# A change to a kernel

A Trainium2 kernel in raw Bass. Each change is traced through the code before it is run; then its result is given, and at the end why.

## The inputs

From the reference program:

~~~python
kernel_name = 'mk_lm_tower_d1_tok_ids768_r4_acb811'
~~~

The reference program's inputs, by name, type and shape:

~~~text
x: int32 [64, 128]
itok_BS_0_1003: int32 [64, 128]
itok_BS_0_5: int32 [64, 128]
mask_BS_i1_0: int32 [64, 128]
L0_tok_problem_table: float32 [12504, 192]
L0_tok_skill_table: float32 [254, 192]
L0_tok_correct_table: float32 [6, 192]
L0_tok_segment_table: float32 [3, 192]
L0_tok_pe: float32 [128, 192]
L0_tok_combine_w: float32 [1, 5]
L0_tok_combine_b: float32 [1]
L0_attn_qkv_w: float32 [2304, 192]
L0_attn_qkv_b: float32 [2304]
L0_attn_proj_w: float32 [192, 768]
L0_attn_proj_b: float32 [192]
L0_ffn_ln1_g: float32 [192]
L0_ffn_ln1_b: float32 [192]
L0_ffn_qkv_w: float32 [192, 576]
L0_ffn_qkv_b: float32 [576]
L0_ffn_proj_w: float32 [192, 192]
L0_ffn_proj_b: float32 [192]
L0_ffn_ln2_g: float32 [192]
L0_ffn_ln2_b: float32 [192]
L0_ffn_gate_w: float32 [192, 8]
L0_ffn_w1: float32 [8, 192, 768]
L0_ffn_b1: float32 [8, 768]
L0_ffn_w2: float32 [8, 768, 192]
L0_ffn_b2: float32 [8, 192]
~~~

## The kernel

This version passes the check below. Parts that the changes do not touch are left out, as marked.

~~~python
from contextlib import ExitStack, contextmanager
import numpy as np
import concourse.bass as bass
from concourse import mybir
F32 = mybir.dt.float32
F16 = mybir.dt.float16
I32 = mybir.dt.int32
U32 = mybir.dt.uint32
ALU = mybir.AluOpType
ACT = mybir.ActivationFunctionType
AX = mybir.AxisListType.X
P = 128
D = 192
DB = D - P
HEADS = 12
HALF = 384
# ... lines 17 to 23 stand in the diff
GROUP = 4
def wait(eng, sem, value):
    if not (isinstance(value, int) and value <= 0):
        eng.wait_ge(sem, value)
def waits_apart(eng, over, *waits):
    waits = [(sem, value if isinstance(value, int) else eng.to_reg(value)) for sem, value in waits]
    eng.wait_ge(*over)
    for sem, value in waits:
        wait(eng, sem, value)
def pipeline(eng, n_seq, turn, alone=1, unroll=2):
    def one_turn(t, place):
        def run(step, behind, *args):
            s = t - behind
            if not isinstance(t, int) or 0 <= s < n_seq:
                step(s, (place - behind) % unroll, *args)
# ... lines 39 to 60 left out
def build(nc, A, out):
    n_seq = A["x"].shape[1]
    S_ALL = n_seq * D
    with ExitStack() as whole:
        def sb(name, shape, dt, ctx=whole):
            return ctx.enter_context(nc.sbuf_tensor(name, shape, dt))
        def sem(name):
            return whole.enter_context(nc.semaphore(name))
# ... lines 69 to 74 left out
        pairs = [whole.enter_context(nc.psum_tensor(f"banks{i}", [P, 2, 512], F32)) for i in range(4)]
# ... lines 76 to 89 left out
def phases(nc, A, out, h_all, ident, ident16, ones_rows, neg_low, half_pow, pairs, sb, sem, n_seq):
    psum = [pairs[i // 2][:, i % 2, :] for i in range(8)]
    with ExitStack() as later:
# ... lines 93 to 95 left out
        given = SecondWeights(kept, sem, n_seq)
# ... lines 97 to 106 left out
def first_attention(nc, A, h_all, ident, ident16, ones_rows, neg_low, half_pow, pairs, given, route, sb, sem, n_seq):
# ... lines 108 to 111 left out
    SCALE = float(HD) ** -0.5 / W2
# ... lines 113 to 128 left out
    rows = [[sb(f"{n}_rows{u}", [P, D], F32) for u in range(2)] for n in ("problem", "skill", "pair")]
# ... lines 130 to 167 left out
    bank_w = [pairs[2][:, u, :] for u in range(2)]
# ... lines 169 to 182 left out
    weights_ready = sem("a_weights_ready")
# ... lines 184 to 225 left out
    with block:
        @block.sync
        def _(sp):
# ... lines 229 to 235 left out
            for m in range(sizes[3]):
                at = n_corr * m
                sp.dma_start(corr_rows[at + 1:at + n_corr, :], tables[2][1:n_corr, :]).then_inc(loaded, 16)
                if m > 0:
                    sp.dma_start(seg_rows[at:at + n_corr, :], tables[3][m, :].partition_broadcast(n_corr)).then_inc(loaded, 16)
# ... lines 241 to 293 left out
        def _(act):
# ... lines 295 to 309 left out
            def take_qk(s, u, j):
                act.wait_ge(part_filled[j], s + 1)
                wait(act, scores_filled[j // 2], s - 1)
                dst, scale = ((q, -SCALE), (k, 1.0))[j % 2]
                nc.scalar.activation(dst[u][:, HALF * (j // 2):HALF * (j // 2 + 1)], bank_w[j % 2][:, 0:HALF], ACT.Copy,
                                     scale=scale).then_inc(qk_ready[j], 1)
# ... lines 316 to 355 left out
        def _(dve):
# ... lines 357 to 454 left out
            def ot_low(t, u, j):
                dve.wait_ge(ot_hi_ready[j], t + 1)
                c = slice(3 * j, 3 * j + 3)
                nc.vector.tensor_tensor(ot_lo[:, c, :].rearrange("p c k -> p (c k)"), bank_o[j][:, 0:HALF],
                                        ot_hi[:, c, :].rearrange("p c k -> p (c k)"), ALU.subtract).then_inc(ot_lo_ready[j], 1)
            def add_output(t, u):
                dve.wait_ge(out_filled, t + 1)
                dve.wait_ge(bias_added, t + 1)
                nc.vector.scalar_tensor_tensor(h_all[:, seq(t)], bank_o[0][:, 0:D], 1.0 / W2, h_all[:, seq(t)],
                                               ALU.mult, ALU.add).then_inc(h_ready, 1)
# ... lines 465 to 468 left out
            dve.wait_ge(weights_ready, 1)
            to_lo(w_qk.a_lo[:], stage[:, 0, :], w_qk.a_hi[:]).then_inc(split_step, 1)
            dve.wait_ge(weights_ready, 2)
            to_lo(w_qk.b_lo[0:DB, :], stage[0:DB, 1, :], w_qk.b_hi[0:DB, :]).then_inc(split_step, 1)
            dve.wait_ge(weights_ready, 5)
# ... lines 474 to 477 left out
            nc.vector.tensor_tensor(bias_out[:], bank_o[0][:, 0:D], bias_out[:], ALU.add).then_inc(split_step, 1)
            dve.wait_ge(weights_ready, 7)
# ... lines 480 to 506 left out
        def _(pe):
# ... lines 508 to 516 left out
            def transpose_y(s, u):
# ... lines 518 to 521 left out
                nc.tensor.transpose(bank_w[0][:, P:2 * P], y[u][:, P:2 * P], ident[:]).then_inc(xt_filled, 1)
# ... lines 523 to 609 left out
class SecondWeights:
# ... lines 611 to 618 left out
        self.norm1 = sb("u_norm1", [P, 4], F32)
        self.norm2 = sb("u_norm2", [P, 4], F32)
        self.bv = sb("u_bv_col", [P, 2], F32)
        self.expert_no = sb("u_expert_no", [P, N_EXP], F32)
        self.token_rows = sb("u_token_rows", [P, n_seq], F32)
        self.loaded = sem("b_loaded")
    def load(self, nc, sp, A, route):
# ... lines 626 to 643 left out
        sp.dma_start(self.expert_no[:], A["expert_no"].partition_broadcast(P)).then_inc(done, 16)
# ... lines 645 to 647 left out
def second_attention(nc, A, h_all, ident, ident16, ones_rows, half_pow, pairs, given, route, mix, table, sb, sem, n_seq):
# ... lines 649 to 652 left out
    SCALE = float(HD) ** -0.5 / (W_SCALE * W_SCALE)
# ... lines 654 to 656 left out
    w_p = given.wp
    w_g = Split(sb, "u_g", N_EXP)
    gain1 = sb("u_gain1", [P, 2], F32)
# ... lines 660 to 662 left out
    bg_hi = sb("u_bg_hi", [33, N_EXP], F16)
    bqk_hi = sb("u_bqk_hi", [97, QK], F16)
    bv = sb("u_bv", [P, 2], F32)
    def ring(name, shape, dt, n=2):
# ... lines 667 to 675 stand in the diff
    xt = ring("u_xt", [P, 4, P], F16)
    q = ring("u_q", [P, CH * P], F32)
    k = ring("u_k", [P, CH * P], F32)
    v_hi = ring("u_v_hi", [P, HEADS, VW], F16)
    v_lo = ring("u_v_lo", [P, HEADS, HD], F16)
    low = ring("u_low", [P, 2, 3], F32)
    prob = ring("u_prob", [P, 2, 3, P], F32)
    pt_hi = ring("u_pt_hi", [P, 2, HALF], F16)
    pt_lo = ring("u_pt_lo", [P, 2, HALF], F16)
# ... lines 685 to 687 left out
    x1 = ring("u_x1_", [P, D], F32)
    stats2 = ring("u_stats2_", [P, 6], F32)
    moments2 = ring("u_moments2_", [P, 2], F32)
    var_eps = ring("u_var_eps", [P, 1], F32)
    rstd2 = ring("u_rstd2_", [P, 1], F32)
    z2 = ring("u_z2_", [P, D], F32)
# ... lines 694 to 708 stand in the diff
    all_ones = sb("u_all_ones", [P, P], F16)
    counted = ring("u_counted", [P, 2, N_EXP], F32)
    place = ring("u_place", [P, N_EXP], F32)
    picked_place = sb("u_picked_place", [P, N_EXP], F32)
    slot_f = ring("u_slot_f", [P, 2], F32)
    slot_now = ring("u_slot_now", [P, 2], I32)
    bank_st = pairs[0:2]
# ... lines 716 to 721 stand in the diff
    hi_ready = sem("b_hi_ready")
    bias_made = sem("b_bias_made")
    bv_made = sem("b_bv_made")
# ... lines 725 to 727 left out
    weights_ready = sem("b_weights_ready")
    consts_ready = sem("b_consts_ready")
    stats1_ready = sem("b_stats1_ready")
# ... lines 731 to 737 stand in the diff
    z_lo_ready = sem("b_z_lo_ready")
    xt_filled = sem("b_xt_filled")
    xt_ready = sem("b_xt_ready")
# ... lines 741 to 759 left out
    x1_ready = sem("b_x1_ready")
    h_ready = sem("b_h_ready")
    stats2_ready = sem("b_stats2_ready")
    moments2_ready = sem("b_moments2_ready")
    eps2_ready = sem("b_eps2_ready")
    rstd2_ready = sem("b_rstd2_ready")
# ... lines 766 to 777 stand in the diff
    e2_ready = sem("b_e2_ready")
    den_ready = sem("b_den_ready")
    gate_ready = sem("b_gate_ready")
    marked = sem("b_marked")
    atf_ready = sem("b_atf_ready")
    picked_ready = sem("b_picked_ready")
# ... lines 784 to 788 left out
    slot_ready = sem("b_slot_ready")
    slot_now_ready = sem("b_slot_now_ready")
    queued = [sem(f"b_queued{u}") for u in range(4)]
# ... lines 792 to 797 stand in the diff
    def capped(t, more):
        return n_seq if isinstance(t, int) and t + more >= n_seq else t + more + 1
    block = nc.Block()
    with block:
        @block.sync
        def _(sp):
# ... lines 804 to 806 left out
            for a in range(TILE // P):
                sp.dma_start(route.total[route.tokens + a * P:route.tokens + (a + 1) * P, :], mix.padding[:, a, 0:D]).then_inc(mix.total_set, 16)
            with sp.Fori(0, n_seq) as t:
                sp.wait_ge(h_ready, t + 1)
                sp.dma_start(route.total[bass.ds(P * t, P), :], h_all[:, seq(t)]).then_inc(mix.total_set, 16)
            table.pad_queues(sp, route, mix)
            for e in range(mix.EARLY):
                sp.wait_ge(mix.lo_ready, 3 * e + 3)
                sp.wait_ge(mix.folded, N_EXP)
                mix.load(sp, A, mix.STAGES + e)
# ... lines 817 to 834 stand in the diff
            def add_x1(t, u):
                pool.wait_ge(x1_ready, t + 1)
                nc.gpsimd.tensor_tensor(h_all[:, seq(t)], h_all[:, seq(t)], x1[u % 2][:], ALU.add).then_inc(h_ready, 1)
            def gap_of(t, u):
                pool.wait_ge(top_ready, t + 1)
# ... lines 840 to 854 stand in the diff
                wait(pool, count_filled, t - 1)
                nc.gpsimd.tensor_tensor(picked_any[u % 2][:], picked[u % 2][:, 0, :], picked[u % 2][:, 1, :], ALU.add).then_inc(any_ready, 1)
            def places(t, u):
                pool.wait_ge(count_out, t + 1)
# ... lines 859 to 893 stand in the diff
                pool.wait_ge(queued[u], 8 * n_seq)
        @block.scalar
        def _(act):
            act.wait_ge(given.loaded, given.LOADS)
            act.wait_ge(gain_ready, 4)
            for w, st, gain in ((w_qk, given.qk, gain1), (w_v, given.v, gain1), (w_g, given.g, gain2)):
                for i, dst in enumerate((w.a_hi, w.b_hi)):
                    nc.scalar.activation(dst[:], st[:, i, :], ACT.Copy, scale=gain[:, i:i + 1]).then_inc(hi_ready, 1)
            def z_high(s, u):
                act.wait_ge(z_ready, s + 1)
# ... lines 904 to 906 left out
            def z2_high(t, u):
                act.wait_ge(z2_ready, t + 1)
                wait(act, queued[u], 8 * (t - u))
# ... lines 910 to 913 left out
            def take_xt(s, u):
# ... lines 915 to 918 left out
                nc.scalar.copy(xt[u % 2][:].rearrange("p c k -> p (c k)"), bank_w[0].bitcast(F16)[:, 0:4 * P]).then_inc(xt_ready, 1)
            def take_q(s, u):
# ... lines 921 to 923 left out
                nc.scalar.activation(q[u % 2][:], bank_w[0][:, 0:HALF], ACT.Copy, scale=-SCALE).then_inc(q_ready, 1)
            def take_k(s, u):
# ... lines 926 to 928 left out
                nc.scalar.activation(k[u % 2][:], bank_w[1][:, 0:HALF], ACT.Copy, scale=1.0).then_inc(k_ready, 1)
            def v_high(s, u):
# ... lines 931 to 933 left out
                nc.scalar.copy(v_hi[u % 2][:, :, 0:HD], bank_w[0][:, 0:D].rearrange("p (h d) -> p h d", d=HD)).then_inc(v_hi_ready, 1)
# ... lines 935 to 950 left out
            def take_xm(t, u):
                act.wait_ge(xm_filled, t + 1)
                wait(act, logits_filled, t)
                nc.scalar.copy(xm[:].rearrange("p k t -> p (k t)"), bank_w[1].bitcast(F16)[:, 0:3 * P]).then_inc(xm_ready, 1)
            def counts(t, u):
                act.wait_ge(count_filled, t + 1)
                wait(act, running_ready, t - 1)
# ... lines 958 to 965 stand in the diff
                run(second_exp, 6)
                run(take_ot, 4)
                run(take_xm, 5)
# ... lines 969 to 980 left out
            pipeline(act, n_seq, turn, AHEAD + 2, 4)
# ... lines 982 to 985 left out
        def _(dve):
# ... lines 987 to 989 left out
            ones = [(o_norm[:, D:D + 1], 1.0)] + [(v_hi[u][:, :, HD:VW], W_SCALE) for u in range(2)]
            ones += [(parts[u][:, NB - 1, i:i + 1], 1.0) for u in range(2) for i in (0, 32)]
            for dst, value in zeros:
                nc.vector.memset(dst, value).then_inc(zeroed, 1)
            dve.wait_ge(zeroed, len(zeros))
            for dst, value in ones:
# ... lines 996 to 1002 stand in the diff
            nc.vector.tensor_tensor(bv[:, 0:1], bank_e[:, 0:1], given.bv[:, 0:1], ALU.add).then_inc(bv_ready, 1)
            nc.vector.tensor_tensor(bv[0:DB, 1:2], bank_e[0:DB, 1:2], given.bv[0:DB, 1:2], ALU.add).then_inc(bv_ready, 1)
            dve.wait_ge(bias_made, 1)
            for r in (64, 96):
                for i in range(2):
                    c = slice(i * HALF, (i + 1) * HALF)
                    nc.vector.tensor_tensor(given.qk_b[r:r + 1, c], bank_w[i][r:r + 1, 0:HALF], given.qk_b[r:r + 1, c], ALU.add
                                            ).then_inc(split_step, 1)
            for r in (0, 32):
                nc.vector.tensor_scalar(bg[r:r + 1, :], bank_o[r:r + 1, 0:N_EXP], W_SCALE, None, ALU.mult).then_inc(split_step, 1)
            dve.wait_ge(split_step, 6)
            for r in (64, 96):
                nc.vector.tensor_scalar(bqk_hi[r:r + 1, :], given.qk_b[r:r + 1, :], W_SCALE, None, ALU.mult).then_inc(split_step, 1)
# ... lines 1016 to 1019 left out
            nc.vector.scalar_tensor_tensor(w_qk.b_lo[96:97, :], given.qk_b[96:97, :], W_SCALE, bqk_hi[96:97, :], ALU.mult,
                                           ALU.subtract).then_inc(split_step, 1)
            nc.vector.tensor_copy(bias_g[0:1, :], bg_hi[0:1, :]).then_inc(split_step, 1)
            nc.vector.tensor_tensor(bias_g[32:33, :], bg[32:33, :], bg_hi[32:33, :], ALU.subtract).then_inc(split_step, 1)
            n_hi = 0
            for w, st, gain in ((w_qk, given.qk, gain1), (w_v, given.v, gain1), (w_g, given.g, gain2)):
                for i, (lo, hi, n) in enumerate(((w.a_lo, w.a_hi, P), (w.b_lo, w.b_hi, P if w is w_g else DB))):
                    n_hi += 1
                    dve.wait_ge(hi_ready, n_hi)
                    nc.vector.scalar_tensor_tensor(lo[0:n, :], st[0:n, i, :], gain[0:n, i:i + 1], hi[0:n, :],
                                                   ALU.mult, ALU.subtract).then_inc(split_step, 1)
            dve.wait_ge(out_bias_made, 1)
            nc.vector.tensor_tensor(w_p[64:65, 1, :], bank_o[64:65, 0:D], given.p_b[64:65, :], ALU.add).then_inc(split_step, 1)
            nc.vector.tensor_scalar(tokens[:], given.token_rows[:], 0.5, -float(TILE), ALU.mult, ALU.add).then_inc(tokens_ready, 1)
            dve.wait_ge(zeroed, len(zeros) + len(ones))
            dve.wait_ge(mix.consts_loaded, mix.CONSTS)
            nc.vector.tensor_scalar(mix.padding[:, :, D], mix.rest[:], 0.5, float(route.tokens), ALU.mult, ALU.add).then_inc(tokens_ready, 1)
            dve.wait_ge(split_step, 21)
            nc.vector.memset(stats1[0][:], 0.0).then_inc(weights_ready, 1)
            dve.wait_ge(weights_ready, 1)
            def first_stats(s, u):
                waits_apart(dve, (weights_ready, 1), (moments1_ready, s - 1))
                nc.vector.bn_stats(stats1[u % 2][:], h_all[:, seq(s)]).then_inc(stats1_ready, 1)
            def first_moments(s, u):
                waits_apart(dve, (weights_ready, 1), (stats1_ready, s + 1), (z_ready, s - 1), (scale1_ready, s - 1))
                nc.vector.bn_aggr(moments1[u % 2][:], stats1[u % 2][:]).then_inc(moments1_ready, 1)
            def make_z(s, u):
                dve.wait_ge(scale1_ready, s + 1)
                wait(dve, x1_ready, s - 3)
                wait(dve, z_lo_ready, s - 3)
                nc.vector.tensor_scalar(z[u][:], h_all[:, seq(s)], moments1[u % 2][:, 0:1], scale1[u % 2][:, 1:2],
                                        ALU.subtract, ALU.mult).then_inc(z_ready, 1)
            def z_low(s, u):
                dve.wait_ge(z_hi_ready, s + 1)
                hi, lo = hi_lo(u)
                nc.vector.tensor_tensor(lo, z[u][:], hi, ALU.subtract).then_inc(z_lo_ready, 1)
            def v_low(s, u):
                dve.wait_ge(v_hi_ready, s + 1)
                nc.vector.tensor_tensor(v_lo[u % 2][:], bank_w[0][:, 0:D].rearrange("p (h d) -> p h d", d=HD),
                                        v_hi[u % 2][:, :, 0:HD], ALU.subtract).then_inc(v_lo_ready, 1)
# ... lines 1060 to 1065 left out
            def pt_low(t, u, j):
                dve.wait_ge(pt_hi_ready[j], t + 1)
                nc.vector.tensor_tensor(pt_lo[j][:], bank_st[j][:, :, 0:HALF], pt_hi[j][:], ALU.subtract).then_inc(pt_lo_ready[j], 1)
            o_view = bank_o[:, 0:HEADS * VW].rearrange("p (h d) -> p h d", d=VW)
            def row_sums(t, u):
# ... lines 1071 to 1073 left out
                nc.vector.reciprocal(recip[:], o_view[:, :, HD]).then_inc(recip_ready, 1)
# ... lines 1075 to 1079 left out
            def make_x1(t, u):
                dve.wait_ge(out_filled, t + 1)
                dve.wait_ge(undo_ready, t + 1)
                wait(dve, h_ready, t - 1)
                nc.vector.scalar_tensor_tensor(x1[u % 2][:], z[u][:], undo[u][:, 0:1], bank_e[:, 0:D], ALU.mult, ALU.add
                                               ).then_inc(x1_ready, 1)
            def second_stats(t, u):
                waits_apart(dve, (weights_ready, 1), (x1_ready, t + 1), (moments2_ready, t - 1))
                nc.vector.bn_stats(stats2[u % 2][:], x1[u % 2][:]).then_inc(stats2_ready, 1)
            def second_moments(t, u):
                waits_apart(dve, (weights_ready, 1), (stats2_ready, t + 1), (z2_ready, t - 1))
                nc.vector.bn_aggr(moments2[u % 2][:], stats2[u % 2][:]).then_inc(moments2_ready, 1)
            def make_z2(t, u):
                w = u % 2
                dve.wait_ge(rstd2_ready, t + 1)
                wait(dve, z2_lo_ready, t - 1)
                nc.vector.tensor_scalar(z2[w][:], x1[w][:], moments2[w][:, 0:1], rstd2[w][:, 0:1],
                                        ALU.subtract, ALU.mult).then_inc(z2_ready, 1)
            def z2_low(t, u):
                dve.wait_ge(z2_hi_ready, t + 1)
                row = rows[u][:, 0:D].bitcast(F16)
# ... lines 1101 to 1127 stand in the diff
                wait(dve, slot_now_ready, t - 1)
                for i in range(2):
                    wait(dve, slot_ready, 2 * t + i)
                    nc.vector.tensor_tensor_reduce(picked_place[:], picked[w][:, i, :], place[w][:], 1.0, 0.0, ALU.mult, ALU.add,
# ... lines 1132 to 1143 stand in the diff
                run(normalise, 7)
                run(make_z2, 8)
                run(pt_low, 6, 1)
                run(pt_low, 6, 0)
# ... lines 1148 to 1154 left out
            pipeline(dve, n_seq, turn, AHEAD + 2, 4)
            dve.wait_ge(running_ready, n_seq)
            dve.wait_ge(mix.folded, N_EXP)
            nc.vector.tensor_tensor(mix.b1[:], bank_e[:, 2 * P:2 * P + N_EXP * HC], mix.b1_raw[:], ALU.add)
# ... lines 1159 to 1162 left out
        def _(pe):
            def mm(dst, lhsT, rhs, start, stop):
                return nc.tensor.matmul(dst, lhsT, rhs, start=start, stop=stop)
            pe.wait_ge(given.loaded, given.LOADS)
            ln1_b, ln2_b = given.norm1, given.norm2
            for c, m in ((0, P), (1, DB)):
                d = slice(c * P, c * P + m)
                mm(bank_e[0:m, c:c + 1], given.v[:, 0, d], ln1_b[:, 1:2], True, False)
                last = mm(bank_e[0:m, c:c + 1], given.v[0:DB, 1, d], ln1_b[0:DB, 3:4], False, True)
            last.then_inc(bv_made, 1)
            for r in (64, 96):
                for i in range(2):
                    c = slice(i * HALF, (i + 1) * HALF)
                    mm(bank_w[i][r:r + 1, 0:HALF], ln1_b[:, 1:2], given.qk[:, 0, c], True, False)
                    mm(bank_w[i][r:r + 1, 0:HALF], ln1_b[0:DB, 3:4], given.qk[0:DB, 1, c], False, True)
            for r in (0, 32):
                mm(bank_o[r:r + 1, 0:N_EXP], ln2_b[:, 1:2], given.g[:, 0, :], True, False)
                last = mm(bank_o[r:r + 1, 0:N_EXP], ln2_b[0:DB, 3:4], given.g[0:DB, 1, :], False, True)
            last.then_inc(bias_made, 1)
            pe.wait_ge(bv_ready, 2)
            pe.wait_ge(split_step, 6)
# ... lines 1184 to 1190 stand in the diff
                dst = bank_w[0].bitcast(F16)
                x = parts[u % 2]
                for i, b in ((0, 0), (1, 3)):
                    nc.tensor.transpose(dst[:, i * P:(i + 1) * P], x[:, b:b + 2, :].rearrange("p c k -> p (c k)"), ident16[:])
                for i, b in ((2, 2), (3, 2), (2, 5), (3, 6)):
                    r = slice(0, DB) if b == 2 else slice(DB, P)
# ... lines 1197 to 1200 left out
            def project(s, u, i):
                if i == 0:
                    pe.wait_ge(xt_ready, s + 1)
# ... lines 1204 to 1210 stand in the diff
                    col = slice((CH * i + c) * P, (CH * i + c + 1) * P)
                    dst = bank_w[i][:, c * P:(c + 1) * P]
                    for n, (x_part, w_part) in enumerate(w_qk.passes(*first, col, c_)):
                        last = mm(dst, w_part, x_part, n == 0, n == 4)
                last.then_inc((q_filled, k_filled)[i], 1)
            def project_v(s, u):
                pe.wait_ge(q_ready, s + 1)
                first, c_ = x_parts(u)
                for n, (x_part, w_part) in enumerate(w_v.passes(*first, slice(0, D), c_)):
                    last = mm(bank_w[0][:, 0:D], x_part, w_part, n == 0, n == 4)
# ... lines 1221 to 1254 left out
            def fold(t, u):
                if isinstance(t, int) and FOLD_AT <= t < FOLD_AT + N_EXP:
                    wait(pe, x1_ready, t)
                    mix.fold(nc, pe, bank_e, given.norm2, t - FOLD_AT)
            def transpose_o(t, u):
                pe.wait_ge(o_ready, t + 1)
                wait(pe, x1_ready, t)
                transpose_x(bank_e, o_norm).then_inc(ot_filled, 1)
            def project_out(t, u):
                pe.wait_ge(ot_ready, t + 1)
                mm(bank_e[:, 0:D], ot[:, 0:P], w_p[:, 0, :], True, False)
                mm(bank_e[:, 0:D], ot[:, P:2 * P], w_p[:, 1, :], False, True).then_inc(out_filled, 1)
# ... lines 1267 to 1273 stand in the diff
                    last = nc.tensor.transpose(dst[:, k * P:(k + 1) * P], rows[u][:, k * DB:(k + 1) * DB].bitcast(F16), ident16[:])
                last.then_inc(xm_filled, 1)
            def gate_logits(t, u):
                pe.wait_ge(xm_ready, t + 1)
                for n, (x_part, w_part) in enumerate(w_g.passes(xm[:, 0, :], xm[:, 1, :], xm[:, 2, :], slice(0, N_EXP))):
                    mm(bank_w[1][:, LOGITS], x_part, w_part, n == 0, False)
# ... lines 1280 to 1286 stand in the diff
                mm(bank_w[1][:, at0 + N_EXP:at0 + 2 * N_EXP], all_ones[:], picked_any[u % 2][:], True, True).then_inc(count_filled, 1)
            def turn(run):
                run(project_v, 1)
# ... lines 1290 to 1306 left out
            pe.wait_ge(x1_ready, n_seq)
# ... lines 1308 to 1310 left out
        self.tokens = n_seq * P
# ... lines 1312 to 1316 left out
class Mixture:
    STAGES = 5
    EARLY = 2
    AHEAD = N_EXP - STAGES
# ... lines 1321 to 1371 left out
    CONSTS = 16 * 6
    def split_high(self, nc, act, e):
        act.wait_ge(self.raw_loaded[e % self.STAGES], self.loads(e))
        u, c = e % self.STAGES, slice(e * HID, (e + 1) * HID)
        nc.scalar.activation(self.w1.a_hi[:, c], self.raw1[u][:, 0, :], ACT.Copy, scale=self.gain[:, 0:1]).then_inc(self.hi_ready, 1)
        nc.scalar.activation(self.w1.b_hi[:, c], self.raw1[u][:, 1, :], ACT.Copy, scale=self.gain[:, 1:2]).then_inc(self.hi_ready, 1)
        nc.scalar.activation(self.w2_hi[:, e * HC:(e + 1) * HC, :], self.raw2[u][:], ACT.Copy, scale=W_SCALE).then_inc(self.hi_ready, 1)
    def split_low(self, nc, dve, e):
        u, c, cc = e % self.STAGES, slice(e * HID, (e + 1) * HID), slice(e * HC, (e + 1) * HC)
        dve.wait_ge(self.hi_ready, 3 * e + 3)
        nc.vector.scalar_tensor_tensor(self.w1.a_lo[:, c], self.raw1[u][:, 0, :], self.gain[:, 0:1], self.w1.a_hi[:, c],
                                       ALU.mult, ALU.subtract).then_inc(self.lo_ready, 1)
        nc.vector.scalar_tensor_tensor(self.w1.b_lo[:, c], self.raw1[u][:, 1, :], self.gain[:, 1:2], self.w1.b_hi[:, c],
                                       ALU.mult, ALU.subtract).then_inc(self.lo_ready, 1)
        nc.vector.scalar_tensor_tensor(self.w2_lo[:, cc, :], self.raw2[u][:], W_SCALE, self.w2_hi[:, cc, :],
                                       ALU.mult, ALU.subtract).then_inc(self.lo_ready, 1)
# ... lines 1388 to 1396 left out
class TileTable:
# ... lines 1398 to 1431 left out
    def make(self, nc, dve, route, mix, bank, spread_out):
# ... lines 1433 to 1445 left out
        nc.vector.tensor_scalar(self.first_start[:], mix.start[:], 1.0 - TILE, None, ALU.add).then_inc(self.prepared, 1)
# ... lines 1447 to 1473 left out
    def spread(self, nc, pe, bank, spread_out, ident):
# ... lines 1475 to 1478 left out
def experts(nc, A, ident, ident16, half_pow, psum, route, mix, table, out, sb, sem):
# ... lines 1480 to 1482 left out
    META = D
    def ring(name, shape, dt, n=2):
        return [sb(f"{name}{u}", shape, dt) for u in range(n)]
# ... lines 1486 to 1488 left out
    is_first = sb("is_first", [P, A2], F32)
    more = sb("more", [P, A2], F32)
    gate = ring("gate", [P, A2], F32, 4)
# ... lines 1492 to 1502 left out
    more_ready = sem("c_more_ready")
    dest_ready = sem("c_dest_ready")
    meta_ready = sem("c_meta_ready")
# ... lines 1506 to 1526 left out
    with block:
        @block.sync
        def _(sp):
            sp.wait_ge(table_ready, 3)
            def load(j, u):
# ... lines 1532 to 1535 left out
                wait(sp, meta_ready, j - 1)
# ... lines 1537 to 1552 left out
        def _(pool):
            def targets(j, u):
                waits_apart(pool, (table_ready, 3), (x_loaded[u % 2], 8 * (j - u % 2) + 16), (y_stored, 32 * (j - 3)))
                nc.gpsimd.tensor_copy(dest[u][:], x_rows[u % 2][:, :, META]).then_inc(dest_ready, 1)
            def scatter(j, u):
                waits_apart(pool, (table_ready, 3), (dest_ready, j + 1), (y_ready, j + 1), (y_stored, 32 * j))
                for a in range(A2):
                    nc.gpsimd.indirect_dma_start(
                        out=route.total, out_offset=bass.IndirectOffsetOnAxis(ap=dest[u][:, a:a + 1].bitcast(U32), axis=0),
                        in_=y_out[u % 2][:, a, :], in_offset=None, compute_op=ALU.add).then_inc(y_stored, 16)
# ... lines 1563 to 1568 left out
        def _(act):
# ... lines 1570 to 1584 left out
            def gelu(j, u, c):
# ... lines 1586 to 1588 left out
                nc.scalar.activation(hf[c][:], bank_h[(HC * u + c) % DEPTH][:, 0:TILE], ACT.Gelu,
                                     bias=mix.b1[:, bass.ds(expert[u] * HC + c, 1)], scale=1.0 / W_SCALE).then_inc(gelu_ready, 1)
# ... lines 1591 to 1609 left out
            act.dma_start(out_rows[HALF_OUT:route.tokens, :].rearrange("(p k) d -> p (k d)", p=P),
                          route.total[HALF_OUT:route.tokens, :].rearrange("(p k) d -> p (k d)", p=P)).then_inc(out_stored, 16)
            act.wait_ge(out_stored, 32)
        @block.vector
        def _(dve):
# ... lines 1615 to 1619 left out
            def h_low(j, u, c):
                dve.wait_ge(h_hi_ready, j * HC + c + 1)
                nc.vector.tensor_tensor(h_lo[c][:], hf[c][:], h_hi[c][:], ALU.subtract).then_inc(h_lo_ready, 1)
            def gates_of(j, u):
                x = x_rows[u % 2]
                waits_apart(dve, (table_ready, 3), (x_loaded[u % 2], 8 * (j - u % 2) + 16))
# ... lines 1626 to 1634 stand in the diff
                nc.vector.scalar_tensor_tensor(y_sum[:], bank_y[u % 2][:, 0:A2 * D].rearrange("p (a d) -> p a d", d=D), 1.0 / W_SCALE,
                                               mix.b2[:, bass.ds(expert[u], 1), :].to_broadcast([P, A2, D]), ALU.mult, ALU.add
                                               ).then_inc(y_sum_ready, 1)
            def gate_y(j, u):
                dve.wait_ge(y_sum_ready, j + 1)
                dve.wait_ge(meta_ready, j + 1)
                wait(dve, y_stored, 32 * (j - 1))
                nc.vector.tensor_tensor(y_out[u % 2][:], y_sum[:], gate[u][:].unsqueeze(2).to_broadcast([P, A2, D]), ALU.mult
# ... lines 1643 to 1746 left out
~~~

## The check

Each version is built for the chip and then run in the instruction-level simulator with its race detector on. The run must end, and the outputs must be finite and agree with the reference within bounds. A version can fail by a data race, a semaphore race, a deadlock, NaN or inf, wrong values, a read of memory that it has not written, or a refusal by the build. The simulator fills memory that was never written with NaN and refuses most reads of bytes that still belong to an earlier tile.

## Change 1, to the kernel above

~~~diff
--- before.py
+++ after.py
@@ -17,7 +17,7 @@
 W_SCALE = 64.0
 LN_EPS = 1e-5
 N_EXP = 8
-ROW = D + 4
+ROW = D + 5
 HID = 768
 HC = HID // P
 TILE = 256
@@ -667,9 +667,8 @@
         return [sb(f"{name}{u}", shape, dt) for u in range(n)]
     stats1 = ring("u_stats1_", [P, 6], F32)
     moments1 = ring("u_moments1_", [P, 2], F32)
-    spread = ring("u_spread", [P, 2], F32)
-    scale1 = ring("u_scale1_", [P, 2], F32)
-    back = ring("u_back", [P, 1], F32)
+    spread = ring("u_spread", [P, 3], F32)
+    scale1 = ring("u_scale1_", [P, 3], F32)
     undo = ring("u_undo", [P, 1], F32, 4)
     z = ring("u_z", [P, D], F32, 4)
     parts = ring("u_parts", [P, NB, DB], F16)
@@ -694,15 +693,12 @@
     rows = ring("u_rows", [P, ROW], F32, 4)
     xm = sb("u_xm", [P, 3, P], F16)
     tokens = sb("u_tokens", [P, n_seq], F32)
-    first_gate = sb("u_first_gate", [P, 1], F32)
-    logits = sb("u_logits", [P, N_EXP], F32)
     top = sb("u_top", [P, 8], F32)
     at = sb("u_at", [P, 8], U32)
-    atf = sb("u_atf", [P, 2], F32)
     gap = sb("u_gap", [P, 1], F32)
-    e2 = sb("u_e2", [P, 1], F32)
     den = sb("u_den", [P, 1], F32)
-    both_pow = sb("u_both_pow", [P, 2], F32)
+    offset = sb("u_offset", [P, 3], F32)
+    powers = sb("u_powers", [P, 3], F32)
     picked = ring("u_picked", [P, 2, N_EXP], F32)
     picked_any = ring("u_picked_any", [P, N_EXP], F16)
     before = sb("u_before", [P, P], F16)
@@ -716,6 +712,7 @@
     bank_w = [pairs[2][:, u, :] for u in range(2)]
     bank_o, bank_e = (pairs[3][:, u, :] for u in range(2))
     LOGITS = slice(2 * P, 2 * P + N_EXP)
+    NUMBERS, FIRST, SECOND = slice(D + 1, D + 3), slice(D + 3, D + 4), slice(D + 4, D + 5)
     COUNTS = slice(2 * P + 2 * N_EXP, 2 * P + 4 * N_EXP)
     zeroed = sem("b_zeroed")
     gain_ready = sem("b_gain_ready")
@@ -731,7 +728,6 @@
     moments1_ready = sem("b_moments1_ready")
     spread_ready = sem("b_spread_ready")
     scale1_ready = sem("b_scale1_ready")
-    back_ready = sem("b_back_ready")
     undo_ready = sem("b_undo_ready")
     z_ready = sem("b_z_ready")
     z_hi_ready = sem("b_z_hi_ready")
@@ -766,12 +762,10 @@
     z2_ready = sem("b_z2_ready")
     z2_hi_ready = sem("b_z2_hi_ready")
     z2_lo_ready = sem("b_z2_lo_ready")
-    first_gate_ready = sem("b_first_gate_ready")
     tokens_ready = sem("b_tokens_ready")
     xm_filled = sem("b_xm_filled")
     xm_ready = sem("b_xm_ready")
     logits_filled = sem("b_logits_filled")
-    logits_out = sem("b_logits_out")
     top_ready = sem("b_top_ready")
     at_ready = sem("b_at_ready")
     gap_ready = sem("b_gap_ready")
@@ -792,6 +786,7 @@
     def seq(s):
         return bass.ts(s, D)
     AHEAD = 3
+    CONSTS = 6
     FOLD_AT = 3
     def hi_lo(u):
         return (parts[u % 2][:, b:b + 3, :].rearrange("p c k -> p (c k)") for b in (0, 3))
@@ -817,18 +812,14 @@
         @block.gpsimd
         def _(pool):
             def first_scale(s, u):
-                waits_apart(pool, (consts_ready, 3), (moments1_ready, s + 1), (z_ready, s - 1))
-                nc.gpsimd.tensor_scalar(spread[u % 2][:, 0:1], moments1[u % 2][:, 1:2], LN_EPS, None, ALU.add).then_inc(spread_ready, 1)
-                nc.gpsimd.tensor_scalar(spread[u % 2][:, 1:2], moments1[u % 2][:, 1:2], 1.0 + LN_EPS, LN_EPS * LN_EPS, ALU.mult, ALU.add
-                                        ).then_inc(spread_ready, 1)
-                pool.wait_ge(spread_ready, 2 * s + 2)
-                nc.gpsimd.tensor_tensor(scale1[u % 2][:], spread[u % 2][:], both_pow[:], ALU.pow).then_inc(scale1_ready, 1)
-                waits_apart(pool, (consts_ready, 3), (scale1_ready, s + 1), (x1_ready, s - 3))
-                nc.gpsimd.tensor_tensor(back[u % 2][:], spread[u % 2][:, 1:2], scale1[u % 2][:, 1:2], ALU.mult).then_inc(back_ready, 1)
-                pool.wait_ge(back_ready, s + 1)
-                nc.gpsimd.tensor_tensor(undo[u][:], back[u % 2][:], scale1[u % 2][:, 0:1], ALU.mult).then_inc(undo_ready, 1)
+                waits_apart(pool, (consts_ready, CONSTS), (moments1_ready, s + 1), (z_ready, s - 1))
+                nc.gpsimd.tensor_scalar(spread[u % 2][:], offset[:], moments1[u % 2][:, 1:2], None, ALU.add).then_inc(spread_ready, 1)
+                pool.wait_ge(spread_ready, s + 1)
+                nc.gpsimd.tensor_tensor(scale1[u % 2][:], spread[u % 2][:], powers[:], ALU.pow).then_inc(scale1_ready, 1)
+                waits_apart(pool, (consts_ready, CONSTS), (scale1_ready, s + 1), (x1_ready, s - 3))
+                nc.gpsimd.tensor_tensor(undo[u][:], scale1[u % 2][:, 2:3], scale1[u % 2][:, 0:1], ALU.mult).then_inc(undo_ready, 1)
             def second_scale(t, u):
-                waits_apart(pool, (consts_ready, 3), (moments2_ready, t + 1), (z2_ready, t - 1))
+                waits_apart(pool, (consts_ready, CONSTS), (moments2_ready, t + 1), (z2_ready, t - 1))
                 nc.gpsimd.tensor_scalar(var_eps[u % 2][:], moments2[u % 2][:, 1:2], LN_EPS, None, ALU.add).then_inc(eps2_ready, 1)
                 pool.wait_ge(eps2_ready, t + 1)
                 nc.gpsimd.tensor_tensor(rstd2[u % 2][:], var_eps[u % 2][:], half_pow[:], ALU.pow).then_inc(rstd2_ready, 1)
@@ -840,15 +831,16 @@
                 wait(pool, e2_ready, t)
                 nc.gpsimd.tensor_tensor(gap[:], top[:, 1:2], top[:, 0:1], ALU.subtract).then_inc(gap_ready, 1)
             def expert_numbers(t, u):
-                waits_apart(pool, (consts_ready, 3), (at_ready, t + 1), (picked_ready, 2 * t))
-                nc.gpsimd.tensor_copy(atf[:], at[:, 0:2]).then_inc(atf_ready, 1)
+                waits_apart(pool, (consts_ready, CONSTS), (at_ready, t + 1), (queued[u], 8 * (t - u)))
+                nc.gpsimd.tensor_copy(rows[u][:, NUMBERS], at[:, 0:2]).then_inc(atf_ready, 1)
+            def take_token(t, u):
+                waits_apart(pool, (consts_ready, CONSTS), (queued[u], 8 * (t - u)))
+                nc.gpsimd.tensor_copy(rows[u][:, D:D + 1], tokens[:, bass.ds(t, 1)]).then_inc(marked, 1)
             def one_hot(t, u):
                 w = u % 2
-                waits_apart(pool, (consts_ready, 3), (atf_ready, t + 1), (slot_ready, 2 * t - 2), (queued[u], 8 * (t - u)))
-                nc.gpsimd.tensor_copy(rows[u][:, D:D + 1], tokens[:, bass.ds(t, 1)]).then_inc(marked, 1)
-                nc.gpsimd.tensor_copy(rows[u][:, D + 1:D + 2], atf[:, 0:1]).then_inc(marked, 1)
+                waits_apart(pool, (consts_ready, CONSTS), (atf_ready, t + 1), (slot_ready, 2 * t - 2))
                 for i in range(2):
-                    nc.gpsimd.tensor_scalar(picked[w][:, i, :], given.expert_no[:], atf[:, i:i + 1], None, ALU.is_equal
+                    nc.gpsimd.tensor_scalar(picked[w][:, i, :], given.expert_no[:], rows[u][:, D + 1 + i:D + 2 + i], None, ALU.is_equal
                                             ).then_inc(picked_ready, 1)
             def either(t, u):
                 pool.wait_ge(picked_ready, 2 * t + 2)
@@ -859,35 +851,44 @@
                 wait(pool, running_ready, t)
                 wait(pool, slot_ready, 2 * t - 2)
                 nc.gpsimd.tensor_tensor(place[u % 2][:], counted[u % 2][:, 0, :], route.running[:], ALU.add).then_inc(place_ready, 1)
+            def count_up(t, u):
                 pool.wait_ge(place_ready, t + 1)
                 nc.gpsimd.tensor_tensor(route.running[:], route.running[:], counted[u % 2][:, 1, :], ALU.add).then_inc(running_ready, 1)
+            def take_slots(t, u):
+                w = u % 2
+                waits_apart(pool, (consts_ready, CONSTS), (slot_ready, 2 * t + 2), (queued[(u + 2) % 4], 8 * (t - 2 - (u + 2) % 4) + 32))
+                nc.gpsimd.tensor_copy(slot_now[w][:], slot_f[w][:]).then_inc(slot_now_ready, 1)
             def enqueue(t, u):
                 w = u % 2
-                waits_apart(pool, (consts_ready, 3), (slot_ready, 2 * t + 2), (queued[(u + 2) % 4], 8 * (t - 2 - (u + 2) % 4) + 32))
-                nc.gpsimd.tensor_copy(slot_now[w][:], slot_f[w][:]).then_inc(slot_now_ready, 1)
-                waits_apart(pool, (consts_ready, 3), (slot_now_ready, t + 1), (marked, 2 * t + 2), (z2_lo_ready, t + 1),
-                            (gate_ready, 2 * t + 2))
+                waits_apart(pool, (consts_ready, CONSTS), (slot_now_ready, t + 1), (marked, t + 1), (z2_lo_ready, t + 1), (e2_ready, t + 1),
+                            (gate_ready, t + 1))
                 for i in range(2):
                     nc.gpsimd.indirect_dma_start(
                         out=route.x_queue, out_offset=bass.IndirectOffsetOnAxis(ap=slot_now[w][:, i:i + 1].bitcast(U32), axis=0),
                         in_=rows[u][:, :], in_offset=None).then_inc(queued[u], 16)
-            nc.gpsimd.memset(both_pow[:], -0.5).then_inc(consts_ready, 1)
+            nc.gpsimd.memset(offset[:], LN_EPS * LN_EPS / (1.0 + LN_EPS)).then_inc(consts_ready, 1)
+            nc.gpsimd.memset(powers[:], -0.5).then_inc(consts_ready, 1)
             nc.gpsimd.memset(all_ones[:], 1.0).then_inc(consts_ready, 1)
-            pool.wait_ge(consts_ready, 2)
+            pool.wait_ge(consts_ready, CONSTS)
+            nc.gpsimd.memset(offset[:, 0:1], LN_EPS).then_inc(consts_ready, 1)
+            nc.gpsimd.memset(powers[:, 2:3], 0.5).then_inc(consts_ready, 1)
             nc.gpsimd.affine_select(out=before[:], in_=all_ones[:], compare_op=ALU.is_gt, fill=0.0, base=0,
                                     pattern=[[1, P]], channel_multiplier=-1).then_inc(consts_ready, 1)
             pool.wait_ge(given.loaded, given.LOADS)
             pool.wait_ge(tokens_ready, 2)
-            pool.wait_ge(consts_ready, 3)
+            pool.wait_ge(consts_ready, CONSTS)
             def turn(run):
                 run(add_x1, 5)
                 run(first_scale, 0)
                 run(second_scale, 4)
                 run(expert_numbers, 5)
                 run(gap_of, 5)
+                run(take_token, 5)
                 run(one_hot, 5)
                 run(places, 6)
+                run(count_up, 6)
                 run(either, 5)
+                run(take_slots, 7)
                 run(enqueue, 7)
             pipeline(pool, n_seq, turn, AHEAD + 2, 4)
             for u in range(4):
@@ -958,8 +959,8 @@
                 nc.scalar.copy(counted[u % 2][:].rearrange("p a e -> p (a e)"), bank_w[1][:, COUNTS]).then_inc(count_out, 1)
             def second_exp(t, u):
                 act.wait_ge(gap_ready, t + 1)
-                wait(act, gate_ready, 2 * t)
-                nc.scalar.activation(e2[:], gap[:], ACT.Exp).then_inc(e2_ready, 1)
+                wait(act, queued[u], 8 * (t - u))
+                nc.scalar.activation(rows[u][:, SECOND], gap[:], ACT.Exp, scale=1.0 / W_SCALE).then_inc(e2_ready, 1)
             act.wait_ge(weights_ready, 1)
             def turn(run):
                 run(v_high, 2)
@@ -996,7 +997,7 @@
                 nc.vector.memset(dst, value).then_inc(zeroed, 1)
             dve.wait_ge(given.loaded, given.LOADS)
             for i in range(2):
-                nc.vector.tensor_scalar(gain1[:, i:i + 1], given.norm1[:, 2 * i:2 * i + 1], W_SCALE, None, ALU.mult).then_inc(gain_ready, 1)
+                nc.vector.tensor_scalar(gain1[:, i:i + 1], given.norm1[:, 2 * i:2 * i + 1], W_SCALE * (1.0 + LN_EPS) ** -0.5, None, ALU.mult).then_inc(gain_ready, 1)
                 nc.vector.tensor_scalar(gain2[:, i:i + 1], given.norm2[:, 2 * i:2 * i + 1], W_SCALE, None, ALU.mult).then_inc(gain_ready, 1)
             dve.wait_ge(gain_ready, 4)
             dve.wait_ge(bv_made, 1)
@@ -1101,27 +1102,19 @@
                 nc.vector.tensor_tensor(row[:, P:2 * P], z2[u % 2][:, 0:P], row[:, 0:P], ALU.subtract)
                 nc.vector.tensor_tensor(row[:, 2 * P + DB:3 * P], z2[u % 2][:, P:D], row[:, 2 * P:2 * P + DB], ALU.subtract
                                         ).then_inc(z2_lo_ready, 1)
-            def take_logits(t, u):
-                dve.wait_ge(logits_filled, t + 1)
-                wait(dve, at_ready, t)
-                nc.vector.tensor_scalar(logits[:], bank_w[1][:, LOGITS], 1.0 / W_SCALE, None, ALU.mult).then_inc(logits_out, 1)
+            logits = bank_w[1][:, LOGITS]
             def largest(t, u):
-                waits_apart(dve, (weights_ready, 1), (logits_out, t + 1), (gap_ready, t))
-                nc.vector.max(top[:], logits[:]).then_inc(top_ready, 1)
+                waits_apart(dve, (weights_ready, 1), (logits_filled, t + 1), (gap_ready, t))
+                nc.vector.max(top[:], logits).then_inc(top_ready, 1)
             def largest_at(t, u):
                 waits_apart(dve, (weights_ready, 1), (top_ready, t + 1), (atf_ready, t))
-                nc.vector.max_index(at[:], top[:], logits[:]).then_inc(at_ready, 1)
+                nc.vector.max_index(at[:], top[:], logits).then_inc(at_ready, 1)
+            def both(t, u):
+                waits_apart(dve, (weights_ready, 1), (e2_ready, t + 1), (gate_ready, t))
+                nc.vector.tensor_scalar(den[:], rows[u][:, SECOND], 1.0, None, ALU.add).then_inc(den_ready, 1)
             def gates(t, u):
-                waits_apart(dve, (weights_ready, 1), (e2_ready, t + 1), (first_gate_ready, t))
-                nc.vector.tensor_scalar(den[:], e2[:], 1.0, None, ALU.add).then_inc(den_ready, 1)
-                dve.wait_ge(den_ready, t + 1)
-                wait(dve, gate_ready, 2 * t)
-                nc.vector.reciprocal(first_gate[:], den[:]).then_inc(first_gate_ready, 1)
-                dve.wait_ge(first_gate_ready, t + 1)
-                wait(dve, queued[u], 8 * (t - u))
-                nc.vector.tensor_tensor(rows[u][:, D + 2:D + 3], first_gate[:], e2[:], ALU.mult).then_inc(gate_ready, 1)
-                dve.wait_ge(gate_ready, 2 * t + 1)
-                nc.vector.tensor_tensor(rows[u][:, D + 3:ROW], first_gate[:], rows[u][:, D + 2:D + 3], ALU.subtract).then_inc(gate_ready, 1)
+                waits_apart(dve, (weights_ready, 1), (den_ready, t + 1), (queued[u], 8 * (t - u)))
+                nc.vector.reciprocal(rows[u][:, FIRST], den[:]).then_inc(gate_ready, 1)
             def slots(t, u):
                 w = u % 2
                 dve.wait_ge(place_ready, t + 1)
@@ -1132,12 +1125,12 @@
                                                    slot_f[w][:, i:i + 1]).then_inc(slot_ready, 1)
             def turn(run):
                 run(make_x1, 8)
-                run(take_logits, 9)
                 run(second_stats, 8)
                 run(largest, 9)
                 run(second_moments, 8)
                 run(largest_at, 9)
                 run(slots, 11)
+                run(both, 10)
                 run(gates, 10)
                 run(row_sums, 7)
                 run(make_z, 4)
@@ -1184,7 +1177,7 @@
             mm(bank_o[64:65, 0:D], bv[:, 0:1], w_p[:, 0, :], True, False)
             mm(bank_o[64:65, 0:D], bv[0:DB, 1:2], w_p[0:DB, 1, :], False, True).then_inc(out_bias_made, 1)
             pe.wait_ge(weights_ready, 1)
-            pe.wait_ge(consts_ready, 3)
+            pe.wait_ge(consts_ready, CONSTS)
             def transpose_z(s, u):
                 pe.wait_ge(z_lo_ready, s + 1)
                 wait(pe, v_lo_ready, s)
@@ -1204,7 +1197,7 @@
                 else:
                     pe.wait_ge(xt_ready, s + 1)
                     wait(pe, k_ready, s)
-                    wait(pe, logits_out, s - AHEAD)
+                    wait(pe, at_ready, s - AHEAD)
                     wait(pe, count_out, s - AHEAD - 1)
                 first, c_ = x_parts(u)
                 for c in range(CH):
@@ -1267,7 +1260,7 @@
             def transpose_z2(t, u):
                 pe.wait_ge(z2_lo_ready, t + 1)
                 pe.wait_ge(k_ready, capped(t, AHEAD))
-                wait(pe, logits_out, t)
+                wait(pe, at_ready, t)
                 wait(pe, count_out, t - 1)
                 dst = bank_w[1].bitcast(F16)
                 for k in range(3):
@@ -1280,7 +1273,7 @@
                 mm(bank_w[1][:, LOGITS], ones_rows[:], bias_g[:], False, True).then_inc(logits_filled, 1)
             def count(t, u):
                 pe.wait_ge(any_ready, t + 1)
-                pe.wait_ge(logits_out, capped(t, 1))
+                pe.wait_ge(at_ready, capped(t, 1))
                 wait(pe, count_out, t)
                 at0 = COUNTS.start
                 mm(bank_w[1][:, at0:at0 + N_EXP], before[:], picked_any[u % 2][:], True, True)
@@ -1626,9 +1619,9 @@
                 nc.vector.tensor_tensor(is_first[:], x[:, :, META + 1], t_e[:, bass.ds(j, 1)].to_broadcast([P, A2]), ALU.is_equal
                                         ).then_inc(first_known, 1)
                 dve.wait_ge(first_known, j + 1)
-                nc.vector.tensor_tensor(more[:], x[:, :, META + 3], is_first[:], ALU.mult).then_inc(more_ready, 1)
+                nc.vector.tensor_tensor(more[:], x[:, :, META + 4], is_first[:], ALU.max).then_inc(more_ready, 1)
                 dve.wait_ge(more_ready, j + 1)
-                nc.vector.tensor_tensor(gate[u][:], x[:, :, META + 2], more[:], ALU.add).then_inc(meta_ready, 1)
+                nc.vector.tensor_tensor(gate[u][:], x[:, :, META + 3], more[:], ALU.mult).then_inc(meta_ready, 1)
             def add_b2(j, u):
                 dve.wait_ge(chunk_used, HC * j + HC)
                 wait(dve, y_ready, j)
~~~

### Trace

1. The diff, hunk by hunk.
- `ROW` goes from D+4 to D+5 (196 to 197 fp32 per row).
- `spread` and `scale1` become [P, 3]; `back` is gone.
- `first_gate`, `logits`, `atf`, `e2` and `both_pow` are gone; `offset` and `powers`, both [P, 3], are new.
- New slices: `NUMBERS` = D+1..D+2, `FIRST` = D+3, `SECOND` = D+4.
- Semaphores `back_ready`, `first_gate_ready` and `logits_out` are gone. `CONSTS = 6` is new.
- Pool: `first_scale`, `expert_numbers`, `one_hot` and `enqueue` are rewritten; `take_token`, `count_up` and `take_slots` are split out; the constant setup has six increments and new waits.
- ACT: `second_exp` writes `rows[u][:, SECOND]` with scale 1/W_SCALE.
- DVE: `gain1` gets a (1+eps)^-0.5 factor; `max` and `max_index` read PSUM; `both` and `gates` replace the old gate chain.
- PE: waits move from `logits_out` to `at_ready`, and `consts_ready` 3 becomes `CONSTS`.
- Experts: columns META+3 and META+4, with `max` then `mult`.

2. Layer-norm algebra. The old spread column 1 was (1+eps)v + eps². The new one is v + eps²/(1+eps), the same value divided by (1+eps). So z grows by (1+eps)^0.5, which `gain1` divides out. `undo` is (v+c)^0.5 times (v+eps)^-0.5, and z times `undo` is (x-m)(v+eps)^-0.5, as before. This needs offset = [eps, c, c] and powers = [-0.5, -0.5, 0.5]; the setup memsets write exactly those. The values agree once the setup has run.

3. First-scale counts. `spread_ready` now has one increment per s, and the wait is s+1: for s=0 it is 1, for s=5 it is 6. `undo` is written after `scale1_ready` s+1 and after `x1_ready` s-3, matching its four slots. `scale1` slot u%2 is rewritten only after `z_ready` s-1, which frees the DVE reader. The remaining reader, `undo` of s-2, is on Pool, ahead of the instruction whose `spread_ready` increment Pool waits for before it rewrites `scale1`. Nothing is left open here.

4. Does Pool's setup reach its own waits? `consts_ready` starts at 0. The order on Pool is:
 - `memset(offset[:], ...)`, +1, value 1;
 - `memset(powers[:], -0.5)`, +1, value 2;
 - `memset(all_ones[:], 1.0)`, +1, value 3;
 - `pool.wait_ge(consts_ready, CONSTS)`, which needs 6;
 - only then `memset(offset[:, 0:1], LN_EPS)`, `memset(powers[:, 2:3], 0.5)` and `affine_select`, worth three more.
 The three missing increments all stand behind the wait on the same queue. The removed line was `pool.wait_ge(consts_ready, 2)`, after two increments, so it could be met.

5. Could another engine supply the missing three? In the printed code every other use of `consts_ready` is a wait: the Pool helpers, Pool's last `pool.wait_ge(consts_ready, CONSTS)` before its pipeline, and PE's `pe.wait_ge(consts_ready, CONSTS)`. The old total was 3, coming from Pool's two memsets and the `affine_select`, and every old final wait was 3. The new total is 3+3 = 6 from Pool alone, equal to the constant. No hunk adds an increment elsewhere. Could `CONSTS` be another value here? The local assignment in `second_attention` is 6; `Mixture.CONSTS` is a class attribute reached as `mix.CONSTS`, so it does not interfere. The value stays at 3 and the wait needs 6.

6. What follows from it. Pool never reaches `pool.wait_ge(given.loaded, ...)` or its pipeline. PE stops at `pe.wait_ge(consts_ready, CONSTS)` after the bias work. DVE gets through `first_stats` and `first_moments` for early s, then `make_z` waits for `scale1_ready`, which Pool never raises. ACT's `z_high` waits for `z_ready`. The sync queue waits for `h_ready`, incremented by Pool's `add_x1`. All five queues end up blocked, on any schedule.

7. Is something refused earlier, at build? `nc.vector.max(top[:], logits)` reads PSUM with one tensor input, which VectorE may do. `max_index` takes `top` in SBUF and `logits` in PSUM, so at most one input is from PSUM; the Trainium skill's PSUM page also exempts the match-load pair. Pool's new operands `offset`, `powers`, `moments1`, `at` and `rows` are all SBUF, so the ban on GpSimd touching PSUM is not met. The pointer scalar `rows[u][:, D + 1 + i:D + 2 + i]` is [P, 1] fp32, one column each for i=0 and 1. ROW grows by four bytes per row in four slots, and the removed tiles offset that; the sum is skipped as small. Lines using ROW for the queue and `x_rows` are left out, but they would follow the constant.

8. Gates. `gap` is at most 0, in units of 64 times the logit; exp(gap/64) gives e2 ≤ 1. `den` = 1+e2 and `FIRST` = 1/den. In experts, max(e2, is_first) is 1 for the first choice and e2 for the second (is_first 0), times 1/den. The columns META+3 and META+4 are D+3 and D+4, as written. The values hold. `second_exp` writes row slot u after `queued[u]` at 8(t-u): for t=4, u=0 that is 32, two DMAs of 16 from t=0. For t=9, u=1 it is 64, that slot's four earlier DMAs. The old e2 readers are covered by the row's four slots.

9. Bank `bank_w[1]`. The logits now stay in PSUM until `max_index` finishes, and `at_ready` comes from that instruction. `project` with i=1 waits `at_ready` s-AHEAD, `transpose_z2` waits `at_ready` t, and `count` waits capped(t, 1). Each old `logits_out` wait has an `at_ready` replacement with the same count. ACT's count copy follows `count_filled`, whose matmul follows `at_ready` of a later tile, and the `transpose_z2` ahead of the next logits waits for `count_out`, so no DVE read of the bank coincides with it. Does the longer hold make a cycle? `largest_at` needs `top_ready` t+1 and `atf_ready` t, and Pool's `expert_numbers` for t-1 needs only `at_ready` t and an older queue slot; it closes.

10. `gates`, `enqueue` and `marked`. `marked` has one increment per t and is waited at t+1; `gate_ready` likewise; `e2_ready` t+1 covers the `SECOND` column, and `one_hot` has waited on `atf_ready` t+1 for the numbers. All 197 columns have a writer before the DMA.

11. Weighing. The arithmetic, column layout and bank handovers trace clean. The one fault is in step 4: Pool waits for 6 on `consts_ready` when only 3 increments precede the wait and the other 3 sit behind it. It is certain on every schedule and is met before any new pipeline code runs. The forecast is a deadlock in the setup of the second attention block, with hidden increments of `consts_ready` the only thing that could change it.

Verdict before the run: it deadlocks (chance of passing: 3 in 100).

### Result

The version deadlocked.

~~~text
DeadlockException: Deadlock detected!
simulate(): machine quiescent with 22 timeline(s) still parked — deadlock:
  core 0 I-3084: parked on SemWait { wait: SyncWait { sync_type: semaphore, id: 109, ant_name: Some("mix_folded"), wait_mode: sem_ge_imm, wait_value: Some(1), wait_reg: None }, receive_overhead_ns: 0 }
  core 0 I-3255: parked on SemWait { wait: SyncWait { sync_type: semaphore, id: 128, ant_name: Some("b_consts_ready"), wait_mode: sem_ge_imm, wait_value: Some(6), wait_reg: None }, receive_overhead_ns: 35 }
  core 0 I-4298: parked on SemWait { wait: SyncWait { sync_type: semaphore, id: 134, ant_name: Some("b_z_ready"), wait_mode: sem_ge_imm, wait_value: Some(1), wait_reg: None }, receive_overhead_ns: 8 }
[cut]
~~~

## Trying a fix

Step 4 found this fault: I-3255 is parked on `b_consts_ready` for 6 while only three memsets precede that wait. It must count 3; the later waits rightly keep `CONSTS`. I-4298 on `b_z_ready` follows as in step 6; the rest of the message is cut.

~~~diff
--- before.py
+++ after.py
@@ -870,5 +870,5 @@
             nc.gpsimd.memset(powers[:], -0.5).then_inc(consts_ready, 1)
             nc.gpsimd.memset(all_ones[:], 1.0).then_inc(consts_ready, 1)
-            pool.wait_ge(consts_ready, CONSTS)
+            pool.wait_ge(consts_ready, 3)
             nc.gpsimd.memset(offset[:, 0:1], LN_EPS).then_inc(consts_ready, 1)
             nc.gpsimd.memset(powers[:, 2:3], 0.5).then_inc(consts_ready, 1)
~~~

Three increments now meet the first wait, and the overwrites of `offset` and `powers` and the `affine_select` stay ordered behind it. Their increments come after that wait, so they cannot race with it, and bring the total to 6 for all later waits. The remaining risk is a fault in the pipeline that the deadlock hid: the longer hold of `bank_w[1]`, the new row layout, or a left-out line that depends on them. Chance of passing: 84 in 100.

The patched version passed the check.

The pass confirms that the mistaken wait was the fault, and the patch cures it: nothing of the change is given up, and no order beyond the three increments is added. The pipeline that the deadlock hid, with the longer hold of `bank_w[1]` and the new row layout, passed in the simulator as a whole; no hunk was tested alone, and the patched version was not run on a chip.

## Why change 1 failed

A queue stopped at a wait cannot run the increments that stand behind it; this comes from the order of the code. Before the change, `pool.wait_ge(consts_ready, 2)` followed two increments, and the waits for the total of 3 came after `affine_select`, so Pool could meet each.

By the order of the code a chip would hang as well (not run): the Trainium skill's page on debugging hangs lists an unsatisfiable semaphore wait as a usual cause.

The trace in hindsight. The forecast was right, and step 4 decided it; step 5 holds too, with its total of 6, all from Pool.

Step 6 has the sync queue wait for `h_ready`, but the message shows I-3084 parked on `mix_folded` for 1, and the printed waits on `mix.folded` ask for `N_EXP`, which is 8. Numbered before Pool's I-3255, I-3084 is probably a wait of the sync queue in left-out lines ahead of the `h_ready` loop. If so, step 6 named the wrong wait for that queue; the cause of the deadlock stands.

Step 9's "Each old `logits_out` wait has an `at_ready` replacement with the same count" is true of PE's three waits only. On DVE, the wait `(logits_out, t + 1)` in `largest` became `(logits_filled, t + 1)`, which is right, because `max` now reads what PE wrote.

Step 8's count holds: each tile puts two DMAs of 16 on the slot's semaphore, so at t=9 the tiles t=1 and t=5 give four DMAs and 64. Its next words, "The old e2 readers are covered by the row's four slots", hold as well: the DMAs of tile t-4 are issued only after its `gate_ready`, which follows the read of `SECOND` in `both`. The step does not mention that `den` has one slot, which `both` guards with `(gate_ready, t)`.

Step 7 leans on left-out lines for the uses of `ROW`. The pass of the patched version settles that for the simulator only.

To carry over. When a change replaces literal semaphore counts by one named total, check each wait separately: a wait in the middle of the sequence that raises the semaphore can ask only for increments that neither stand behind it on its own engine nor depend on work that does.
